# A change to a kernel

A Trainium2 kernel in Tile for eight cores. Each change is traced through the code before it is run; then its result is given, and at the end why.

## The reference

~~~python
import numpy as np
import jax
import jax.numpy as jnp
def _softmax(x, axis=-1):
    return jax.nn.softmax(x, axis=axis)
def _gelu(x):
    return jax.nn.gelu(x, approximate=True)
def _silu(x):
    return jax.nn.silu(x)
def _sigmoid(x):
    return jax.nn.sigmoid(x)
def _layernorm(x, axis=-1, eps=1e-05):
    m = jnp.mean(x, axis=axis, keepdims=True)
    v = jnp.var(x, axis=axis, keepdims=True)
    return (x - m) / jnp.sqrt(v + eps)
def _scatter_add(tgt, idx, src, axis=0):
    return tgt.at[idx].add(src)
def _segment_sum(src, seg, n):
    return jax.ops.segment_sum(src, seg, n)
kernel_name = 'mk_flamingo_gated_d1_seqx_r4_2f8323'
def setup_float32(seed: int=0):
    np.random.seed(seed)
    _w = jnp.asarray
    def _rec_inputs():
        import jax
        import jax.numpy as jnp
        _rk = jax.random.key(0)
        x = -7.109e-05 + 0.9999 * jax.random.normal(jax.random.fold_in(_rk, 1), (16, 128, 1024), jnp.float32)
        _lenS = 128 - jax.random.randint(jax.random.fold_in(_rk, 7), (16,), 0, max(1, 128 // 4) + 1, jnp.int32)
        _lenS2 = 128 - jax.random.randint(jax.random.fold_in(_rk, 8), (16,), 0, max(1, 128 // 4) + 1, jnp.int32)
        _ctx_4096P = jax.random.normal(jax.random.fold_in(_rk, 11), (16, 16, 1024), jnp.float32)
        _ctx_4096c = jax.random.dirichlet(jax.random.fold_in(_rk, 511), 0.3 * jnp.ones((16,), jnp.float32), (16, 128))
        _ctx_4096t = jnp.einsum('bsk,bkd->bsd', _ctx_4096c, _ctx_4096P)
        _ctx_4096t = _ctx_4096t * jax.lax.rsqrt(jnp.mean(jnp.square(_ctx_4096t)) + 1e-12) * 0.953939
        ctx_4096 = -2.6191e-05 + 0.999952 * (_ctx_4096t + 0.3 * jax.random.normal(jax.random.fold_in(_rk, 611), (16, 128, 1024), jnp.float32))
        _g = jax.random.normal(jax.random.fold_in(_rk, 9001), (2, 1), jnp.float32)
        _g = jnp.sign(_g) * jnp.maximum(jnp.abs(_g), 1.0) + (_g == 0) * 1.0
        g_xattn = _g[0]
        g_ffn = _g[1]
        return (x, ctx_4096, g_xattn, g_ffn)
    x, ctx_4096, g_xattn, g_ffn = _rec_inputs()
    def _L0_xattn_setup():
        import jax, jax.numpy as jnp
        import numpy as np
        TEXT_DIM = 1024
        FEATURE_DIM = 1024
        def _xavier_uniform(key, shape):
            fan_in, fan_out = (shape[1], shape[0])
            limit = float(np.sqrt(6.0 / (fan_in + fan_out)))
            return jax.random.uniform(key, shape, jnp.float32, -limit, limit)
        key = jax.random.key(0)
        k1, k2, k3, k4 = jax.random.split(key, 4)
        text = jax.random.normal(k1, (8, 512, TEXT_DIM), jnp.float32)
        features = jax.random.normal(k2, (8, 144, FEATURE_DIM), jnp.float32)
        Wq = _xavier_uniform(k3, (FEATURE_DIM, TEXT_DIM))
        bq = jnp.zeros((FEATURE_DIM,), jnp.float32)
        Wk = _xavier_uniform(k4, (FEATURE_DIM, FEATURE_DIM))
        bk = jnp.zeros((FEATURE_DIM,), jnp.float32)
        return {'text': text, 'features': features, 'Wq': Wq, 'bq': bq, 'Wk': Wk, 'bk': bk}
    _L0_xattn_all = _L0_xattn_setup()
    _L0_xattn_in = {k: v for k, v in _L0_xattn_all.items() if k in ('Wq', 'bq', 'Wk', 'bk')}
    del _L0_xattn_all
    def _L0_ffn_setup():
        import jax, jax.numpy as jnp
        import numpy as np
        IN_F = 1024
        OUT_F = 1024
        RANK = 8
        NUM_EXPERTS = 64
        TOP_K = 16
        ROUTER_DIM = 16
        ALPHA = 32
        SCALING = ALPHA / TOP_K
        BOTTLENECK = NUM_EXPERTS * RANK
        key = jax.random.key(0)
        ks = jax.random.split(key, 5)
        x = jax.random.normal(ks[0], (4, 1024, IN_F), dtype=jnp.float32)
        bound_a = float(np.sqrt(6.0 / IN_F))
        A_w = jax.random.uniform(ks[1], (BOTTLENECK, IN_F), jnp.float32, -bound_a, bound_a)
        B_w = jax.random.normal(ks[2], (OUT_F, BOTTLENECK), dtype=jnp.float32) * 0.02
        Wq_w = jax.random.normal(ks[3], (ROUTER_DIM, IN_F), dtype=jnp.float32) * 0.02
        keys = jax.random.normal(ks[4], (NUM_EXPERTS, ROUTER_DIM), dtype=jnp.float32) * 0.01
        return {'x': x, 'A_w': A_w, 'B_w': B_w, 'Wq_w': Wq_w, 'keys': keys}
    _L0_ffn_all = _L0_ffn_setup()
    _L0_ffn_in = {k: v for k, v in _L0_ffn_all.items() if k in ('A_w', 'B_w', 'Wq_w', 'keys')}
    del _L0_ffn_all
    return {'x': x, 'ctx_4096': ctx_4096, 'g_xattn': g_xattn, 'g_ffn': g_ffn, 'L0_xattn_Wq': _L0_xattn_in['Wq'], 'L0_xattn_bq': _L0_xattn_in['bq'], 'L0_xattn_Wk': _L0_xattn_in['Wk'], 'L0_xattn_bk': _L0_xattn_in['bk'], 'L0_ffn_A_w': _L0_ffn_in['A_w'], 'L0_ffn_B_w': _L0_ffn_in['B_w'], 'L0_ffn_Wq_w': _L0_ffn_in['Wq_w'], 'L0_ffn_keys': _L0_ffn_in['keys']}
def reference_float32(x, ctx_4096, g_xattn, g_ffn, L0_xattn_Wq, L0_xattn_bq, L0_xattn_Wk, L0_xattn_bk, L0_ffn_A_w, L0_ffn_B_w, L0_ffn_Wq_w, L0_ffn_keys):
    import jax
    import jax.numpy as jnp
    def _L0_xattn_ref(text, features, Wq, bq, Wk, bk):
        import jax, jax.numpy as jnp
        import numpy as np
        TEXT_DIM = 1024
        FEATURE_DIM = 1024
        def _xavier_uniform(key, shape):
            fan_in, fan_out = (shape[1], shape[0])
            limit = float(np.sqrt(6.0 / (fan_in + fan_out)))
            return jax.random.uniform(key, shape, jnp.float32, -limit, limit)
        Q = jnp.einsum('btx,dx->btd', text, Wq) + bq
        K = jnp.einsum('bpx,dx->bpd', features, Wk) + bk
        scale = 1.0 / jnp.sqrt(jnp.asarray(K.shape[-1], K.dtype))
        scores = jnp.einsum('btd,bpd->btp', Q, K) * scale
        attn = jax.nn.softmax(scores, axis=-1)
        attended = jnp.einsum('btp,bpd->btd', attn, features)
        return attended
    def _L0_ffn_ref(x, A_w, B_w, Wq_w, keys):
        import jax, jax.numpy as jnp
        import numpy as np
        IN_F = 1024
        OUT_F = 1024
        RANK = 8
        NUM_EXPERTS = 64
        TOP_K = 16
        ROUTER_DIM = 16
        ALPHA = 32
        SCALING = ALPHA / TOP_K
        BOTTLENECK = NUM_EXPERTS * RANK
        q = jnp.einsum('bsd,rd->bsr', x, Wq_w)
        scores = jnp.einsum('bsr,er->bse', q, keys)
        top_vals, top_idx = jax.lax.top_k(scores, TOP_K)
        top_w = jax.nn.softmax(top_vals, axis=-1)
        gate = jnp.sum(jax.nn.one_hot(top_idx, NUM_EXPERTS, dtype=top_w.dtype) * top_w[..., None], axis=-2)
        z = jnp.einsum('bsd,nd->bsn', x, A_w)
        z = z.reshape(*z.shape[:-1], NUM_EXPERTS, RANK)
        z_gated = (z * gate[..., None]).reshape(*z.shape[:-2], BOTTLENECK)
        out = jnp.einsum('bsn,on->bso', z_gated, B_w) * SCALING
        return out
    x = x + jnp.tanh(g_xattn[0]) * _L0_xattn_ref(_layernorm(x, axis=-1), ctx_4096, L0_xattn_Wq, L0_xattn_bq, L0_xattn_Wk, L0_xattn_bk)
    x = x + jnp.tanh(g_ffn[0]) * _L0_ffn_ref(_layernorm(x, axis=-1), L0_ffn_A_w, L0_ffn_B_w, L0_ffn_Wq_w, L0_ffn_keys)
    return x
_drawn_inputs = setup_float32
def setup_float32(seed=0):
    import zlib
    import numpy as np
    out = dict(_drawn_inputs(seed))
    spreads = {'L0_xattn_bq': (0.0, 0.52), 'L0_xattn_bk': (0.0, 0.8)}
    factors = {}
    for name, (base, spread) in spreads.items():
        noise = np.random.default_rng([zlib.crc32(name.encode()), seed]).standard_normal(out[name].shape)
        drawn = base * np.exp(spread * noise) if base else spread * noise
        out[name] = jnp.asarray(drawn.astype(out[name].dtype))
    for name, factor in factors.items():
        out[name] = (out[name] * factor).astype(out[name].dtype)
    return out
def setup_inputs():
    return {k: jnp.asarray(v).astype(jnp.bfloat16) for k, v in setup_float32(0).items()}
def reference(**inputs):
    out = reference_float32(**{k: v.astype(jnp.float32) for k, v in inputs.items()})
    return jax.tree.map(lambda v: v.astype(jnp.bfloat16), out)
~~~

## The kernel

This version passes the check below.

~~~python
import concourse.bass as bass
from concourse import mybir
from concourse.libnrt import (
    PhysicalAddress,
    get_dma_mask_from_physical,
    logical_to_physical_core_id,
)
from concourse.masks import make_identity
BF = mybir.dt.bfloat16
F32 = mybir.dt.float32
AF = mybir.ActivationFunctionType
OP = mybir.AluOpType
AX = mybir.AxisListType
EPS = 1e-5
NEG = -3.0e38
ALL8 = ("core_a", "core_b", "hbm")
def input_shard_spec():
    return {
        "x": (ALL8, None, None),
        "ctx_4096": (ALL8, None, None),
        "L0_xattn_Wq": (None, ("core_a", "core_b")),
        "L0_xattn_Wk": (None, "hbm"),
        "L0_ffn_A_w": (ALL8, None),
        "L0_ffn_B_w": (ALL8, None),
    }
def _to_rank0(arm):
    rank = arm.logical % 8
    me = int(arm) % 128
    dst = logical_to_physical_core_id(arm.logical - rank, arm.node_id_4, trn_type="TRN2")
    pa = PhysicalAddress.from_phys(dst)
    return rank, pa, get_dma_mask_from_physical(me, dst)
def kernel(tc, ins, outs):
    nc = tc.nc
    x, ctx = ins["x"], ins["ctx_4096"]
    Wq, Wk = ins["L0_xattn_Wq"], ins["L0_xattn_Wk"]
    bq = ins["L0_xattn_bq"]
    A, B = ins["L0_ffn_A_w"], ins["L0_ffn_B_w"]
    Wr, keys = ins["L0_ffn_Wq_w"], ins["L0_ffn_keys"]
    gx, gf = ins["g_xattn"], ins["g_ffn"]
    out = outs[0]
    GROUPS = [list(range(8))]
    RUNS = [((1, 3), (3, 6), (6, 8)), ((1, 3), (3, 6), (6, 8)), ((1, 3), (3, 6), (6, 8)), ((1, 3), (3, 6), (6, 8))]
    with (
        tc.sbuf_pool(name="main", bufs=1) as sb,
        tc.sbuf_pool(name="work", bufs=2) as wk,
        tc.psum_pool(name="ps", bufs=4) as ps,
        tc.psum_pool(name="acc", bufs=1) as pacc,
    ):
        m_cols = (128, 128, 256)
        mall = [sb.tile([128, 8, 2 * n + n // 128], BF, name=f"mall{j}") for j, n in enumerate(m_cols)]
        wall_a = sb.tile([128, 8, 512], BF, name="wall_a")
        wall_b = sb.tile([128, 8, 512], BF, name="wall_b")
        gat = [
            [sb.tile([128, hi - lo, 512], BF, name=f"gat{p}_{lo}") for lo, hi in RUNS[p]] for p in range(4)
        ]
        wq_sb = sb.tile([128, 8, 256], BF, name="wq_sb")
        wk_sb = [sb.tile([128, 8, 256], BF, name=f"wk_sb{c}") for c in range(2)]
        bq_sb = sb.tile([128, 8], BF, name="bq_sb")
        xs = [sb.tile([128, 1024], BF, name=f"xs{b}") for b in range(2)]
        cs = [sb.tile([128, 1024], BF, name=f"cs{b}") for b in range(2)]
        a_sb = sb.tile([64, 1024], BF, name="a_sb")
        b_sb = sb.tile([128, 512], BF, name="b_sb")
        wr_sb = sb.tile([16, 1024], BF, name="wr_sb")
        key_sb = sb.tile([64, 16], BF, name="key_sb")
        g_sb = sb.tile([128, 2], BF, name="g_sb")
        wq_v = Wq.rearrange("(p k) c -> p k c", k=8)
        wk_v = Wk.rearrange("(p k) c -> p k c", k=8)
        k_lo, k_hi = slice(0, 4), slice(4, 8)
        nc.sync.dma_start(wk_sb[0][:, k_lo, :], wk_v[:, k_lo, 0:256])
        nc.scalar.dma_start(wq_sb[:, k_lo, :], wq_v[:, k_lo, :])
        nc.sync.dma_start(wk_sb[0][:, k_hi, :], wk_v[:, k_hi, 0:256])
        nc.scalar.dma_start(wq_sb[:, k_hi, :], wq_v[:, k_hi, :])
        nc.scalar.dma_start(bq_sb[:], bq.rearrange("(p k) -> p k", k=8))
        nc.sync.dma_start(xs[0][:], x[0])
        nc.sync.dma_start(wk_sb[1][:, k_lo, :], wk_v[:, k_lo, 256:512])
        nc.sync.dma_start(wk_sb[1][:, k_hi, :], wk_v[:, k_hi, 256:512])
        nc.sync.dma_start(xs[1][:], x[1])
        nc.scalar.preload_act_table_set("natural_log_exp_and_others")
        nc.sync.dma_start(wr_sb[:], Wr[:, :])
        nc.sync.dma_start(key_sb[:], keys[:, :])
        nc.sync.dma_start(g_sb[:, 0:1], gx[:].partition_broadcast(128))
        nc.sync.dma_start(g_sb[:, 1:2], gf[:].partition_broadcast(128))
        warm = sb.tile([128, 512], BF, name="warm")
        nc.vector.memset(warm[:], 0.0)
        eps_t = sb.tile([128, 1], F32, name="eps_t")
        nc.vector.memset(eps_t[:], EPS)
        ident = sb.tile([128, 128], BF, name="ident")
        make_identity(nc, ident[:])
        x2p = [[pacc.tile([128, 512], F32, name=f"x2_{b}{h}") for h in range(2)] for b in range(2)]
        with tc.collective(
            replica_groups=GROUPS,
            shared_outs=[t[:] for t in (*mall, wall_a, wall_b, *(t for g in gat for t in g))],
            sems=17,
        ) as cc:
            s_m, s_wa, s_wb = cc.sems[0:3], cc.sems[3], cc.sems[4]
            s_g = [cc.sems[5 + 3 * p : 8 + 3 * p] for p in range(4)]
            def clear_banks():
                for i in range(7):
                    b, h = divmod(i % 4, 2)
                    nc.tensor.matmul(x2p[b][h][:], warm[:, 0:128], warm[:], start=True, stop=True)
            def keep_warm(n):
                pw = ps.tile([128, 512], F32, name="pw", tag="ps")
                for _ in range(n):
                    nc.tensor.matmul(pw[:], warm[:, 0:128], warm[:], start=True, stop=True)
            def m_acc(c, i):
                return x2p[0][0][:, i * 256 : (i + 1) * 256] if c == 0 else x2p[1][i][:, 0:256]
            def m_mm(c, k0, k1):
                for k in range(k0, k1):
                    for i in range(2):
                        nc.tensor.matmul(
                            m_acc(c, i), wq_sb[:, k, i * 128 : (i + 1) * 128], wk_sb[c][:, k, :],
                            start=False, stop=(k == 7), skip_group_check=True,
                        )
            def m_send(j):
                c, n = (0, 128) if j < 2 else (1, 256)
                c0 = 128 * j if j < 2 else 0
                mine = sb.tile([128, 2 * n + n // 128], BF, name=f"mine{j}")
                pu = ps.tile([128, 2], F32, name=f"pu{j}", tag="ps")
                for y in range(n // 128):
                    for k in range(8):
                        nc.tensor.matmul(
                            pu[:, y : y + 1], wk_sb[c][:, k, c0 + y * 128 : c0 + (y + 1) * 128], bq_sb[:, k : k + 1],
                            start=(k == 0), stop=(k == 7),
                        )
                if c == 0:
                    nc.scalar.copy(
                        mine[:, 0:256].rearrange("p (i n) -> p i n", i=2),
                        x2p[0][0][:].rearrange("p (i n) -> p i n", i=2)[:, :, c0 : c0 + 128],
                    )
                else:
                    for i in range(2):
                        nc.scalar.copy(mine[:, i * 256 : (i + 1) * 256], m_acc(c, i))
                nc.scalar.mul(mine[:, 2 * n : 2 * n + n // 128], pu[:, 0 : n // 128], 1.0 / 32)
                inc = cc.remote_dma_broadcast_einops(mall[j][:], mine[:], remote_sem=s_m[j], repeat="R p f -> S p R f")
                cc.wait_inc(s_m[j], inc, acquire=[mall[j][:]])
            xnT = sb.tile([128, 8, 2, 128], BF, name="xnT")
            rstd1 = [sb.tile([128, 1], F32, name=f"rstd1_{b}") for b in range(2)]
            h1 = [sb.tile([128, 1], F32, name=f"hl_{b}") for b in range(2)]
            st1 = [sb.tile([128, 2, 6], F32, name=f"st{b}") for b in range(2)]
            mv1 = [sb.tile([128, 2], F32, name=f"mv{b}") for b in range(2)]
            xn = [sb.tile([128, 1024], BF, name=f"xn{b}") for b in range(2)]
            def ln1_stats(b, h):
                nc.vector.bn_stats(st1[b][:, h, :], xs[b][:, h * 512 : (h + 1) * 512])
            def ln1_rstd(b):
                nc.vector.bn_aggr(mv1[b][:], st1[b][:].rearrange("p a b -> p (a b)"))
                ln = wk.tile([128, 1], F32, name="ln")
                nc.scalar.activation(ln[:], mv1[b][:, 1:2], AF.Ln, bias=eps_t[:])
                nc.scalar.activation(rstd1[b][:], ln[:], AF.Exp, scale=-0.5)
                nc.scalar.mul(h1[b][:], ln[:], 0.5)
            def ln1_xn(b):
                nc.vector.tensor_scalar(xn[b][:], xs[b][:], mv1[b][:, 0:1], rstd1[b][:], OP.subtract, OP.mult)
            def xn_trans(b):
                px = [ps.tile([128, 4, 128], BF, name=f"px{j}", tag="ps") for j in range(2)]
                for k in range(8):
                    nc.tensor.transpose(px[k // 4][:, k % 4, :], xn[b][:, k * 128 : (k + 1) * 128], ident[:])
                nc.vector.tensor_copy(xnT[:, 0:4, b, :], px[0][:])
                (nc.vector.tensor_copy if b else nc.scalar.copy)(xnT[:, 4:8, b, :], px[1][:])
            wm_a = sb.tile([128, 512], BF, name="wm_a")
            wm_b = sb.tile([128, 512], BF, name="wm_b")
            asum = sb.tile([64, 1], F32, name="asum")
            ac = sb.tile([64, 1024], BF, name="ac")
            def a_sum():
                nc.scalar.activation(ac[:], a_sb[:], AF.Identity, accum_out=asum[:])
            def a_center():
                nc.vector.tensor_scalar(asum[:], asum[:], 1.0 / 1024, None, OP.mult)
                nc.vector.tensor_scalar(ac[:], a_sb[:], asum[:], None, OP.subtract)
            def a_share():
                pa = ps.tile([128, 8, 64], BF, name="pa", tag="ps")
                for k in range(8):
                    nc.tensor.transpose(pa[:, k, :], ac[:, k * 128 : (k + 1) * 128], ident[:64, :64])
                nc.vector.tensor_copy(wm_a[:], pa[:].rearrange("p k n -> p (k n)"))
                inc = cc.remote_dma_broadcast_einops(wall_a[:], wm_a[:], remote_sem=s_wa, repeat="R p f -> S p R f")
                cc.wait_inc(s_wa, inc, acquire=[wall_a[:]])
            def b_share():
                pb = ps.tile([128, 4, 128], BF, name="pb", tag="ps")
                for k in range(4):
                    nc.tensor.transpose(pb[:, k, :], b_sb[:, k * 128 : (k + 1) * 128], ident[:])
                nc.scalar.mul(wm_b[:], pb[:].rearrange("p k n -> p (k n)"), tg[:, 1:2])
            def b_send():
                inc = cc.remote_dma_broadcast_einops(wall_b[:], wm_b[:], remote_sem=s_wb, repeat="R p f -> S p R f")
                cc.wait_inc(s_wb, inc, acquire=[wall_b[:]])
            gT = sb.tile([128, 8, 256], BF, name="gT")
            uf = [sb.tile([128, 2, n // 128], F32, name=f"uf{j}") for j, n in enumerate(m_cols)]
            flip = [0]
            def g_tile(h, yy, b, act=None, bank=None):
                j, y2 = (yy, 0) if yy < 2 else (2, yy - 2)
                fresh = bank is not None
                if fresh:
                    c0 = 256 + h * 128
                    pg = x2p[1][bank][:, c0 : c0 + 128]
                else:
                    pg = ps.tile([128, 128], F32, name="pg", tag="ps")[:]
                for k in range(8):
                    ab, i = divmod(k, 2)
                    c0 = i * m_cols[j] + y2 * 128
                    nc.tensor.matmul(
                        pg, mall[j][:, ab * 2 + h, c0 : c0 + 128], xnT[:, k, b, :],
                        start=(k == 0 and not fresh), stop=(k == 7), skip_group_check=fresh,
                    )
                dst = gT[:, h * 4 + yy, b * 128 : (b + 1) * 128]
                flip[0] ^= 1
                if act is not None:
                    flip[0] = act
                if flip[0]:
                    nc.scalar.activation(dst, pg, AF.Identity, bias=uf[j][:, h, y2 : y2 + 1], scale=1.0 / 32)
                else:
                    nc.vector.tensor_scalar(dst, pg, 1.0 / 32, uf[j][:, h, y2 : y2 + 1], OP.mult, OP.add)
            T = [dict(), dict()]
            cT = sb.tile([128, 8, 2, 128], BF, name="cT")
            def c_trans(b):
                T[b]["pc"] = pc = [ps.tile([128, 4, 128], BF, name=f"pc{j}", tag="ps") for j in range(2)]
                for k in range(8):
                    nc.tensor.transpose(pc[k // 4][:, k % 4, :], cs[b][:, k * 128 : (k + 1) * 128], ident[:])
            def c_evac(b):
                nc.vector.tensor_copy(cT[:, 0:4, b, :], T[b]["pc"][0][:])
                nc.scalar.copy(cT[:, 4:8, b, :], T[b]["pc"][1][:])
            tg = sb.tile([128, 2], F32, name="tg")
            tgr = [sb.tile([128, 1], F32, name=f"tgr{b}") for b in range(2)]
            def gates():
                neg1 = sb.tile([128, 2], F32, name="neg1")
                nc.gpsimd.memset(neg1[:], -1.0)
                nc.gpsimd.tensor_scalar(tg[:], g_sb[:], 40.0, None, OP.min)
                nc.scalar.activation(tg[:], tg[:], AF.Exp, scale=2.0)
                nc.gpsimd.tensor_scalar(tg[:], tg[:], 1.0, None, OP.add)
                nc.gpsimd.tensor_tensor(tg[:], tg[:], neg1[:], OP.pow)
                nc.gpsimd.tensor_scalar(tg[:], tg[:], -2.0, 1.0, OP.mult, OP.add)
                for b in range(2):
                    nc.gpsimd.tensor_scalar(tgr[b][:], tg[:, 0:1], rstd1[b][:], None, OP.mult)
                nc.gpsimd.tensor_scalar(tg[:, 1:2], tg[:, 1:2], 2.0, None, OP.mult)
            rsum = sb.tile([16, 1], F32, name="rsum")
            wrc = sb.tile([16, 1024], BF, name="wrc")
            keyT = sb.tile([16, 64], BF, name="keyT")
            wrT = sb.tile([128, 8, 64], BF, name="wrT")
            def router_sum():
                nc.scalar.activation(wrc[:], wr_sb[:], AF.Identity, accum_out=rsum[:])
            def router_weights():
                nc.gpsimd.tensor_scalar(rsum[:], rsum[:], 1.0 / 1024, None, OP.mult)
                nc.gpsimd.tensor_scalar(wrc[:], wr_sb[:], rsum[:], None, OP.subtract)
            def router_keys():
                pk = ps.tile([16, 64], BF, name="pk", tag="ps")
                nc.tensor.transpose(pk[:], key_sb[:], ident[:64, :64])
                nc.vector.tensor_copy(keyT[:], pk[:])
            def router_weights_mm():
                pr = ps.tile([128, 8, 64], F32, name="pr", tag="ps")
                for k in range(8):
                    nc.tensor.matmul(pr[:, k, :], wrc[:, k * 128 : (k + 1) * 128], keyT[:], start=True, stop=True)
                nc.scalar.copy(wrT[:], pr[:])
            def scores(b):
                d = T[b]
                d["pS"] = pS = ps.tile([128, 128], F32, name="pS", tag="ps")
                for n, k in enumerate((0, 4, 1, 5, 2, 6, 3, 7)):
                    nc.tensor.matmul(
                        pS[:], gT[:, k, b * 128 : (b + 1) * 128], cT[:, k, b, :], start=(n == 0), stop=(n == 7)
                    )
            def row_max(b):
                T[b]["nmx"] = nmx = wk.tile([128, 1], F32, name="nmx")
                nc.vector.reduce_max(nmx[:], T[b]["pS"][:], axis=AX.X, negate=True)
            def softmax(b):
                d = T[b]
                nmx = d["nmx"]
                P = wk.tile([128, 128], BF, name="P")
                rs = wk.tile([128, 1], F32, name="rs")
                nc.scalar.activation(P[:], d["pS"][:], AF.Exp, bias=nmx[:], accum_out=rs[:])
                ri = wk.tile([128, 1], F32, name="ri")
                nc.vector.reciprocal(ri[:], rs[:])
                d["Pn"] = Pn = [wk.tile([128, 128], BF, name=f"Pn{j}") for j in range(2)]
                for j in (1, 0):
                    nc.vector.tensor_scalar(Pn[j][:], P[:], ri[:], tg[:, 0:1] if j else tgr[b][:], OP.mult, OP.mult)
            def x_part(b, h, eng):
                copy = nc.scalar.copy if eng == "act" else nc.vector.tensor_copy
                copy(x2p[b][h][:], xs[b][:, h * 512 : (h + 1) * 512])
            def p_trans(b):
                d = T[b]
                d["PT"] = PT = [wk.tile([128, 128], BF, name=f"PT{j}") for j in range(2)]
                for j in (1, 0):
                    pT = ps.tile([128, 128], BF, name="pT", tag="ps")
                    nc.tensor.transpose(pT[:], d["Pn"][j][:], ident[:])
                    nc.vector.tensor_copy(PT[j][:], pT[:])
            def y_mm(b, h):
                d = T[b]
                if not h:
                    d["yT"] = wk.tile([128, 8, 128], BF, name="yT")
                yT, hs = d["yT"], slice(h * 4, h * 4 + 4)
                pt = ps.tile([128, 4, 128], F32, name="pt", tag="ps")
                for k in range(4):
                    c0 = (h * 4 + k) * 128
                    nc.tensor.matmul(pt[:, k, :], ident[:], xnT[:, h * 4 + k, b, :], start=True, stop=False)
                    nc.tensor.matmul(pt[:, k, :], cs[b][:, c0 : c0 + 128], d["PT"][0][:], start=False, stop=True)
                nc.scalar.copy(yT[:, hs, :], pt[:])
            def x2_mm(b):
                for h in range(2):
                    nc.tensor.matmul(
                        x2p[b][h][:], T[b]["PT"][1][:], cs[b][:, h * 512 : (h + 1) * 512],
                        start=False, stop=True, skip_group_check=True,
                    )
            def stats2(b):
                d = T[b]
                st2 = wk.tile([128, 2, 6], F32, name="st2")
                for h in range(2):
                    nc.vector.bn_stats(st2[:, h, :], x2p[b][h][:])
                mv2 = wk.tile([128, 2], F32, name="mv2")
                ln2 = wk.tile([128, 1], F32, name="ln2")
                d["f"] = f = wk.tile([128, 1], F32, name="f")
                nc.vector.bn_aggr(mv2[:], st2[:].rearrange("p a b -> p (a b)"))
                nc.scalar.activation(ln2[:], mv2[:, 1:2], AF.Ln, bias=eps_t[:])
                nc.scalar.activation(f[:], ln2[:], AF.Exp, scale=-0.5, bias=h1[b][:])
            def ctx_router():
                pC = ps.tile([128, 64], F32, name="pC", tag="ps")
                for k in range(8):
                    nc.tensor.matmul(pC[:], cT[:, k, 1, :], wrT[:, k, :], start=(k == 0), stop=(k == 7))
                T[1]["cr"] = cr = sb.tile([128, 64], BF, name="cr")
                nc.vector.tensor_copy(cr[:], pC[:])
            def x_router():
                T[1]["pR"] = pR = x2p[0][0][:, 0:64]
                for k in range(8):
                    nc.tensor.matmul(
                        pR, xnT[:, k, 1, :], wrT[:, k, :], start=(k == 0), stop=False, skip_group_check=True
                    )
            def p_router():
                nc.tensor.matmul(
                    T[1]["pR"], T[1]["PT"][0][:], T[1]["cr"][:], start=False, stop=True, skip_group_check=True
                )
            def router_mm(b):
                d = T[b]
                pR = ps.tile([128, 64], F32, name="pR", tag="ps")[:]
                d["pR"] = pR
                for k in range(8):
                    nc.tensor.matmul(pR, d["yT"][:, k, :], wrT[:, k, :], start=(k == 0), stop=(k == 7))
            def top16(b):
                d = T[b]
                pR, f = d["pR"], d["f"]
                m8 = wk.tile([128, 2, 8], F32, name="m8")
                r2 = wk.tile([128, 64], F32, name="r2")
                d["r3"] = r3 = wk.tile([128, 64], F32, name="r3")
                d["nb"] = nb = wk.tile([128, 1], F32, name="nb")
                nc.vector.max(m8[:, 0, :], pR)
                nc.vector.match_replace(r2[:], m8[:, 0, :], pR, NEG)
                nc.vector.max(m8[:, 1, :], r2[:])
                nc.vector.tensor_scalar(nb[:], m8[:, 0, 0:1], f[:], -1.0, OP.mult, OP.mult)
                nc.vector.match_replace(r3[:], m8[:, 1, :], r2[:], NEG)
            def zmm(b):
                d = T[b]
                d["pz"] = []
                for e0 in (0, 4):
                    pz = ps.tile([128, 32, 8], F32, name="pz", tag="ps")
                    d["pz"].append(pz)
                    for k in range(8):
                        nc.tensor.matmul(
                            pz[:].rearrange("p e r -> p (e r)"),
                            d["yT"][:, k, :], wall_a[:, e0 : e0 + 4, k * 64 : (k + 1) * 64],
                            start=(k == 0), stop=(k == 7),
                        )
            def gate_exp(b):
                d = T[b]
                d["e"] = e = wk.tile([128, 64], F32, name="e")
                nc.scalar.activation(e[:], d["pR"], AF.Exp, bias=d["nb"][:], scale=d["f"][:])
            def gate(b):
                d = T[b]
                ge = wk.tile([128, 64], F32, name="ge")
                gs = wk.tile([128, 1], F32, name="gs")
                nc.vector.scalar_tensor_tensor(ge[:], d["r3"][:], -1.0e38, d["e"][:], OP.is_lt, OP.mult, accum_out=gs[:])
                gi = wk.tile([128, 1], F32, name="gi")
                nc.vector.reciprocal(gi[:], gs[:])
                nc.vector.tensor_scalar(gi[:], gi[:], d["f"][:], None, OP.mult)
                d["zg"] = zg = [wk.tile([128, 32, 8], BF, name=f"zg{j}") for j in range(2)]
                for j in range(2):
                    es = slice(32 * j, 32 * j + 32)
                    nc.vector.scalar_tensor_tensor(
                        zg[j][:], d["pz"][j][:], gi[:],
                        ge[:, es].unsqueeze(2).to_broadcast([128, 32, 8]), OP.mult, OP.mult,
                    )
            def gate_trans(b):
                d = T[b]
                d["zT"] = zT = [wk.tile([128, 2, 128], BF, name=f"zT{j}") for j in range(2)]
                for j in range(2):
                    pq = ps.tile([128, 2, 128], BF, name="pq", tag="ps")
                    zf = d["zg"][j][:].rearrange("p e r -> p (e r)")
                    for k in range(2):
                        nc.tensor.transpose(pq[:, k, :], zf[:, k * 128 : (k + 1) * 128], ident[:])
                    if j:
                        nc.vector.tensor_copy(zT[j][:], pq[:])
                    else:
                        nc.scalar.copy(zT[j][:], pq[:])
            def out_mm(b, h, k0=0, k1=4):
                d = T[b]
                for k in range(k0, k1):
                    nc.tensor.matmul(
                        x2p[b][h][:], d["zT"][k // 2][:, k % 2, :],
                        wall_b[:, 4 * h : 4 * h + 4, k * 128 : (k + 1) * 128],
                        start=False, stop=(k == 3), skip_group_check=True,
                    )
            def send(b, h):
                d, p = T[b], 2 * b + h
                r = sb.tile([128, 512], BF, name=f"res{p}")
                d[f"res{h}"] = r
                if b and h:
                    nc.vector.tensor_copy(r[:], x2p[b][h][:])
                else:
                    nc.scalar.copy(r[:], x2p[b][h][:])
                for arm in tc.SwitchCoreId([mybir.EngineType.Pool]):
                    rank, pa_, mask = _to_rank0(arm)
                    if rank:
                        g = next(i for i, (lo, hi) in enumerate(RUNS[p]) if lo <= rank < hi)
                        cc.remote_dma(
                            gat[p][g][:, rank - RUNS[p][g][0], :], r[:], remote_sem=s_g[p][g],
                            pid=pa_.pnc, routing_id=pa_.rid, dma_engine_mask=mask,
                        )
                    else:
                        for (lo, hi), sem, t in zip(RUNS[p], s_g[p], gat[p]):
                            total = 0
                            for q in range(lo, hi):
                                src = logical_to_physical_core_id(arm.logical + q, arm.node_id_4, trn_type="TRN2")
                                total += bin(get_dma_mask_from_physical(src, int(arm) % 128)).count("1")
                            cc.wait_inc(sem, total, acquire=[t[:]])
            ov = out.rearrange("(r b) t d -> b t r d", b=2)
            def store(b, h, first=0, last=4):
                p, hs = 2 * b + h, slice(h * 512, (h + 1) * 512)
                for g in range(first, last):
                    if g == 0:
                        nc.sync.dma_start(out[b][:, hs], T[b][f"res{h}"][:])
                    else:
                        lo, hi = RUNS[p][g - 1]
                        nc.sync.dma_start(
                            ov[b, :, lo:hi, hs], gat[p][g - 1][:], cond=(pid == 0), bounds_check="skip_entire_dma"
                        )
            L0 = ((0, 0), (1, 0), (0, 1), (1, 1))
            L1 = ((0, 2), (1, 2), (0, 3), (1, 3))
            with tc.manual_schedule():
                clear_banks()
                m_mm(0, 0, 8)
                ln1_stats(0, 0)
                ln1_stats(0, 1)
                m_send(0)
                m_send(1)
                nc.gpsimd.memset(a_sb[0:1, 0:1], 0.0)
                nc.sync.dma_start(a_sb[:], A[:, :])
                pid = nc.sync.partition_id()
                ln1_rstd(0)
                m_mm(1, 0, 8)
                ln1_xn(0)
                m_send(2)
                for b in range(2):
                    nc.gpsimd.memset(cs[b][0:1, 0:1], 0.0)
                    nc.sync.dma_start(cs[b][:], ctx[b])
                nc.gpsimd.memset(b_sb[0:1, 0:1], 0.0)
                nc.sync.dma_start(b_sb[:], B[:, :])
                ln1_stats(1, 0)
                xn_trans(0)
                nc.vector.tensor_copy(uf[0][:], mall[0][:, 0:2, 256:257])
                ln1_stats(1, 1)
                ln1_rstd(1)
                g_tile(*L0[0], 0, 0)
                nc.vector.tensor_copy(uf[1][:], mall[1][:, 0:2, 256:257])
                ln1_xn(1)
                g_tile(*L0[1], 0, 1)
                a_sum()
                g_tile(*L0[2], 0, 0)
                xn_trans(1)
                a_center()
                gates()
                g_tile(*L0[3], 0, 1)
                g_tile(*L0[0], 1, 1, 0)
                router_sum()
                router_weights()
                a_share()
                router_keys()
                g_tile(*L0[1], 1, 0, 1)
                nc.vector.tensor_copy(uf[2][:], mall[2][:, 0:2, 512:514])
                x_part(0, 0, "dve")
                g_tile(*L1[0], 0, 0)
                g_tile(*L1[1], 0, 1)
                x_part(0, 1, "dve")
                c_trans(0)
                c_evac(0)
                g_tile(*L1[2], 0, 1)
                g_tile(*L1[3], 0, 0)
                b_share()
                b_send()
                scores(0)
                row_max(0)
                softmax(0)
                g_tile(*L0[2], 1, 0, 1)
                g_tile(*L0[3], 1, 1, 0)
                router_weights_mm()
                p_trans(0)
                nc.vector.memset(x2p[1][1][:, 384:512], 0.0)
                x2_mm(0)
                y_mm(0, 0)
                y_mm(0, 1)
                stats2(0)
                g_tile(*L1[0], 1, 0)
                c_trans(1)
                c_evac(1)
                router_mm(0)
                top16(0)
                zmm(0)
                gate_exp(0)
                x_part(1, 0, "act")
                gate(0)
                g_tile(*L1[1], 1, 1)
                g_tile(*L1[2], 1, 1)
                g_tile(*L1[3], 1, 1, 1)
                ctx_router()
                gate_trans(0)
                scores(1)
                x_part(1, 1, "act")
                row_max(1)
                softmax(1)
                out_mm(0, 0)
                send(0, 0)
                store(0, 0)
                out_mm(0, 1, 0, 2)
                p_trans(1)
                out_mm(0, 1, 2, 3)
                x2_mm(1)
                y_mm(1, 0)
                y_mm(1, 1)
                stats2(1)
                x_router()
                p_router()
                out_mm(0, 1, 3, 4)
                zmm(1)
                top16(1)
                gate_exp(1)
                send(0, 1)
                store(0, 1)
                gate(1)
                gate_trans(1)
                out_mm(1, 0)
                send(1, 0)
                out_mm(1, 1)
                send(1, 1)
                store(1, 0, 0, 2)
                store(1, 1, 0, 1)
                store(1, 0, 2)
                store(1, 1, 1)
~~~

## The check

Each version is built for the chip and then run in the instruction-level simulator with its race detector on. The run must end, and the outputs must be finite and agree with the reference within bounds. A version can fail by a data race, a semaphore race, a deadlock, NaN or inf, wrong values, a read of memory that it has not written, or a refusal by the build. The simulator fills memory that was never written with NaN and refuses most reads of bytes that still belong to an earlier tile. Tile gives a tile its slot at its first write; tiles of one tag take their slots in the order in which the code first writes them, while other ready work may be reordered; a deadlock over slots is found when the kernel is built.

## Change 1, to the kernel above

~~~diff
--- before.py
+++ after.py
@@ -39,7 +39,9 @@
     gx, gf = ins["g_xattn"], ins["g_ffn"]
     out = outs[0]
     GROUPS = [list(range(8))]
-    RUNS = [((1, 3), (3, 6), (6, 8)), ((1, 3), (3, 6), (6, 8)), ((1, 3), (3, 6), (6, 8)), ((1, 3), (3, 6), (6, 8))]
+    HEAD = ((1, 3, 1), (3, 6, 1), (6, 8, 1))
+    TAIL = ((1, 2, 1), (2, 5, 2), (3, 6, 2), (6, 8, 1))
+    RUNS = [[range(*g) for g in gs] for gs in (HEAD, HEAD, TAIL, TAIL)]
     with (
         tc.sbuf_pool(name="main", bufs=1) as sb,
         tc.sbuf_pool(name="work", bufs=2) as wk,
@@ -51,7 +53,7 @@
         wall_a = sb.tile([128, 8, 512], BF, name="wall_a")
         wall_b = sb.tile([128, 8, 512], BF, name="wall_b")
         gat = [
-            [sb.tile([128, hi - lo, 512], BF, name=f"gat{p}_{lo}") for lo, hi in RUNS[p]] for p in range(4)
+            [sb.tile([128, len(g), 512], BF, name=f"gat{p}_{g[0]}") for g in RUNS[p]] for p in range(4)
         ]
         wq_sb = sb.tile([128, 8, 256], BF, name="wq_sb")
         wk_sb = [sb.tile([128, 8, 256], BF, name=f"wk_sb{c}") for c in range(2)]
@@ -90,10 +92,10 @@
         with tc.collective(
             replica_groups=GROUPS,
             shared_outs=[t[:] for t in (*mall, wall_a, wall_b, *(t for g in gat for t in g))],
-            sems=17,
+            sems=19,
         ) as cc:
             s_m, s_wa, s_wb = cc.sems[0:3], cc.sems[3], cc.sems[4]
-            s_g = [cc.sems[5 + 3 * p : 8 + 3 * p] for p in range(4)]
+            s_g = [cc.sems[5:8], cc.sems[8:11], cc.sems[11:15], cc.sems[15:19]]
             def clear_banks():
                 for i in range(7):
                     b, h = divmod(i % 4, 2)
@@ -340,14 +342,12 @@
                 nc.vector.match_replace(r3[:], m8[:, 1, :], r2[:], NEG)
             def zmm(b):
                 d = T[b]
-                d["pz"] = []
-                for e0 in (0, 4):
-                    pz = ps.tile([128, 32, 8], F32, name="pz", tag="ps")
-                    d["pz"].append(pz)
-                    for k in range(8):
+                d["pz"] = [ps.tile([128, 32, 8], F32, name=f"pz{j}", tag="ps") for j in range(2)]
+                for j, ks in ((0, range(4)), (1, range(4)), (0, range(4, 8)), (1, range(4, 8))):
+                    for k in ks:
                         nc.tensor.matmul(
-                            pz[:].rearrange("p e r -> p (e r)"),
-                            d["yT"][:, k, :], wall_a[:, e0 : e0 + 4, k * 64 : (k + 1) * 64],
+                            d["pz"][j][:].rearrange("p e r -> p (e r)"),
+                            d["yT"][:, k, :], wall_a[:, 4 * j : 4 * j + 4, k * 64 : (k + 1) * 64],
                             start=(k == 0), stop=(k == 7),
                         )
             def gate_exp(b):
@@ -400,28 +400,28 @@
                 for arm in tc.SwitchCoreId([mybir.EngineType.Pool]):
                     rank, pa_, mask = _to_rank0(arm)
                     if rank:
-                        g = next(i for i, (lo, hi) in enumerate(RUNS[p]) if lo <= rank < hi)
+                        g = next(i for i, run in enumerate(RUNS[p]) if rank in run)
                         cc.remote_dma(
-                            gat[p][g][:, rank - RUNS[p][g][0], :], r[:], remote_sem=s_g[p][g],
+                            gat[p][g][:, RUNS[p][g].index(rank), :], r[:], remote_sem=s_g[p][g],
                             pid=pa_.pnc, routing_id=pa_.rid, dma_engine_mask=mask,
                         )
                     else:
-                        for (lo, hi), sem, t in zip(RUNS[p], s_g[p], gat[p]):
+                        for run, sem, t in zip(RUNS[p], s_g[p], gat[p]):
                             total = 0
-                            for q in range(lo, hi):
+                            for q in run:
                                 src = logical_to_physical_core_id(arm.logical + q, arm.node_id_4, trn_type="TRN2")
                                 total += bin(get_dma_mask_from_physical(src, int(arm) % 128)).count("1")
                             cc.wait_inc(sem, total, acquire=[t[:]])
             ov = out.rearrange("(r b) t d -> b t r d", b=2)
-            def store(b, h, first=0, last=4):
+            def store(b, h, first=0, last=5):
                 p, hs = 2 * b + h, slice(h * 512, (h + 1) * 512)
-                for g in range(first, last):
+                for g in range(first, min(last, 1 + len(RUNS[p]))):
                     if g == 0:
                         nc.sync.dma_start(out[b][:, hs], T[b][f"res{h}"][:])
                     else:
-                        lo, hi = RUNS[p][g - 1]
+                        run = RUNS[p][g - 1]
                         nc.sync.dma_start(
-                            ov[b, :, lo:hi, hs], gat[p][g - 1][:], cond=(pid == 0), bounds_check="skip_entire_dma"
+                            ov[b, :, run[0] : run[-1] + 1 : run.step, hs], gat[p][g - 1][:], cond=(pid == 0), bounds_check="skip_entire_dma"
                         )
             L0 = ((0, 0), (1, 0), (0, 1), (1, 1))
             L1 = ((0, 2), (1, 2), (0, 3), (1, 3))
@@ -455,16 +455,16 @@
                 g_tile(*L0[1], 0, 1)
                 a_sum()
                 g_tile(*L0[2], 0, 0)
+                g_tile(*L0[3], 0, 1)
                 xn_trans(1)
                 a_center()
                 gates()
-                g_tile(*L0[3], 0, 1)
+                router_keys()
                 g_tile(*L0[0], 1, 1, 0)
                 router_sum()
                 router_weights()
+                g_tile(*L0[1], 1, 0, 1)
                 a_share()
-                router_keys()
-                g_tile(*L0[1], 1, 0, 1)
                 nc.vector.tensor_copy(uf[2][:], mall[2][:, 0:2, 512:514])
                 x_part(0, 0, "dve")
                 g_tile(*L1[0], 0, 0)
@@ -478,11 +478,11 @@
                 b_send()
                 scores(0)
                 row_max(0)
+                g_tile(*L0[2], 1, 0, 1)
                 softmax(0)
-                g_tile(*L0[2], 1, 0, 1)
                 g_tile(*L0[3], 1, 1, 0)
+                p_trans(0)
                 router_weights_mm()
-                p_trans(0)
                 nc.vector.memset(x2p[1][1][:, 384:512], 0.0)
                 x2_mm(0)
                 y_mm(0, 0)
@@ -513,24 +513,24 @@
                 p_trans(1)
                 out_mm(0, 1, 2, 3)
                 x2_mm(1)
+                out_mm(0, 1, 3, 4)
+                send(0, 1)
+                store(0, 1)
                 y_mm(1, 0)
+                stats2(1)
                 y_mm(1, 1)
-                stats2(1)
                 x_router()
                 p_router()
-                out_mm(0, 1, 3, 4)
                 zmm(1)
                 top16(1)
                 gate_exp(1)
-                send(0, 1)
-                store(0, 1)
                 gate(1)
                 gate_trans(1)
                 out_mm(1, 0)
                 send(1, 0)
                 out_mm(1, 1)
                 send(1, 1)
-                store(1, 0, 0, 2)
+                store(1, 0, 0, 3)
                 store(1, 1, 0, 1)
-                store(1, 0, 2)
+                store(1, 0, 3)
                 store(1, 1, 1)
~~~

### Trace

1. The hunks, in the diff's order.
 - `RUNS` becomes lists of ranges. HEAD serves p=0,1 and TAIL serves p=2,3.
 - `gat` tiles take `len(g)` rows and the name `g[0]`.
 - `sems` goes from 17 to 19, and `s_g` is sliced by hand.
 - `zmm` allocates `pz0` and `pz1` (tag `ps`) together and runs k in two halves alternately.
 - `send` and `store` index through the ranges. The DRAM slice gains a step, and `last` defaults to 5.
 - First schedule hunk: `g_tile(*L0[3], 0, 1)` and `router_keys` move up, and `a_share` moves down one tile.
 - Second: one `g_tile` goes before `softmax(0)`, and `p_trans(0)` before `router_weights_mm`.
 - Third: the last k of `out_mm(0,1)`, `send(0,1)` and `store(0,1)` move up. `stats2(1)` goes between the two `y_mm(1,·)`, and the final stores are resplit.

2. Do the ranges cover every sender once? HEAD gives {1,2}, {3,4,5}, {6,7}. TAIL gives range(1,2)={1}, range(2,5,2)={2,4}, range(3,6,2)={3,5}, range(6,8)={6,7}. Ranks 1 to 7 appear once in each. TAIL lengths 1+2+2+2 give 7 rows, as do HEAD's 2+3+2, so SBUF does not grow. TAIL names such as `gat2_1`, `gat2_2`, `gat2_3`, `gat2_6` are distinct.

3. Do semaphores overlap or miscount? Indices 0–2 are `s_m`, 3 `s_wa`, 4 `s_wb`, then [5:8], [8:11], [11:15], [15:19], so index 18 is the last of 19. Each list has as many entries as its runs, so `zip` drops nothing. For p=2, rank 4 gets `g=1` and `index(4)=1`, writes `gat[2][1][:,1,:]` and raises `s_g[2][1]`. Rank 0 sums the mask bits for q=2 and q=4 on that semaphore and acquires that same tile. Rank 5 gets g=2, row 1; rank 1 gets g=0, row 0; rank 7 gets g=3, row 1. No semaphore is shared by two sends, so each total is met only by its own sources.

4. Do the strided stores land properly? For range(2,5,2) the slice is `2:5:2`, rows 2 and 4. For range(3,6,2) it is `3:6:2`, rows 3 and 5. For range(1,2) it is `1:2:1`. The shapes are [128,2,512] or [128,1,512] on both sides, and the last dimension stays contiguous at 512. The step lies on the DRAM side, so the partition rule for SBUF operands is untouched. The pairs {2,4} and {3,5} interleave but share no element.

5. Is every group stored once? For HEAD, `min(5, 1+3)` gives g=0..3. For p=2, `store(1,0,0,3)` gives g=0,1,2 and `store(1,0,3)` gives 3,4. For p=3, `store(1,1,0,1)` gives 0 and `store(1,1,1)` gives 1..4. Each follows the `send` that defines `res` and acquires its `gat` tile. The waits sit in a Pool switch, and no later Pool computation feeds what the other ranks send. No cycle forms between cores.

6. `zmm`: two groups are now open at once. Does one `start` clear the other? The Trainium skill's PSUM page states that `first_mm` clears the bits of the whole 2 KiB bank on the quadrants written. `pz0` is 32·8·4 = 1024 bytes and padded to a bank, so `pz0` and `pz1` hold different banks. The order is pz0 k0–3, pz1 k0–3, pz0 k4–7, pz1 k4–7. Start comes at k=0 and stop at k=7 of each, and no k is lost. `4*j : 4*j+4` gives 0:4 and 4:8, as `e0` did, and `gate` reads `d["pz"][j]` in that order.

7. Slots of `ps`, four in all. At `zmm(0)` the live tiles are pR, pz0 and pz1, and the next `pg` takes the fourth. pR ends at `gate_exp(0)`; pz0 and pz1 end at `gate(0)`, which on DVE comes before the next tiles' evacuations. In the tail pR lies in `x2p[0][0]`, so the two `pt` and two `pz` fit. Each `pt` is freed by an ACT copy that depends only on earlier PE work.

8. First schedule hunk. `L0[3]` = (1,1) with b=0 reads `xnT[:, k, 0, :]`, written by `xn_trans(0)`, plus `mall[1]` and `uf[1]`, both set earlier. The `flip` sequence is 1,0,1,0 as before, so this tile's evacuation is on DVE before the `xn_trans(1)` copies, in the same relative order as PE. `router_keys` needs only `key_sb` and `ident`. The fresh tiles for b=1 follow `xn_trans(1)`. `a_share` still follows `a_center`, and nothing between reads `wall_a`.

9. Do the fresh tiles still start on zeros? `(*L0[0],1,1,0)` uses `x2p[1][0][:,256:384]`, and `(*L0[1],1,0,1)` uses `x2p[1][1][:,384:512]`. `clear_banks` writes zero over whole banks and sets the bits, while `m_mm(1)` touches only 0:256 with `start=False`. No other tensor write reaches those columns first.

10. Second schedule hunk. `(*L0[2],1,0,1)` writes `x2p[1][1][:,256:384]` and evacuates on DVE, after `row_max` and before the `reciprocal`. It does not depend on softmax, so DVE cannot stall on itself. `p_trans(0)` takes two slots, emptied by DVE, and `pr` is emptied on ACT after the `L0[3]` evacuation. `wrT` is first read by `router_mm(0)`, still later. The memset of columns 384:512 follows the evacuation of `L0[1]`.

11. Third hunk. Is `x2p[0][1]` complete when sent? `out_mm(0,1)` runs k=0,1, then 2, then 3 with `start=False`, and the copy in `send(0,1)` follows. Does `x_router`'s `start=True` harm it? It clears bank `x2p[0][0]`, whose result `send(0,0)` already copied out. That write-after-read in a tracked tile is ordered by Tile.

12. `stats2(1)` reads `x2p[1][h]` after `x2_mm(1)`. On ACT the order is the yT first half, Ln, Exp, then the yT second half. Ln needs DVE's `bn_aggr`, which needs only PE work already issued. `f` exists before `top16(1)`. The `wk` tag `f` has two buffers for two batches.

13. Weighing: no trace reaches a failure. The riskiest new access is the pair of strided stores of interleaved rows into `out`. `ov[b, :, run[0] : run[-1] + 1 : run.step, hs]` gives disjoint rows of matching shape. The paired `pz` groups close on separate banks. A pass is forecast, with the remaining doubt on how stepped slices and interleaved DRAM rows are handled.

Verdict before the run: it passes the check (chance of passing: 88 in 100).

### Result

The version passed the check.

## Why change 1 passed

A near version gave wrong values:

~~~text
AssertionError: relative error 1.778179e-01 > 2e-2
assert 0.17781785056249463 < 0.02
~~~

From that version to this one:

~~~diff
--- before.py
+++ after.py
@@ -531,4 +531,6 @@
                 out_mm(1, 1)
                 send(1, 1)
-                store(1, 0)
+                store(1, 0, 0, 3)
+                store(1, 1, 0, 1)
+                store(1, 0, 3)
                 store(1, 1, 1)
~~~

The easiest place to break was the resplit of the last stores. Each `send` fills a `res` tile and the remote `gat` groups, but `out` receives only what some `store` call names. For p=3, TAIL has four runs, so g runs 0 to 4: `store(1, 1, 0, 1)` writes g=0, this core's own half, and `store(1, 1, 1)` writes g=1 to 4. For p=2, `store(1, 0, 0, 3)` and `store(1, 0, 3)` cover 0 to 2 and 3 to 4.

The near version had `store(1, 0)` and `store(1, 1, 1)` but no call with g=0 for p=3, so `out[1][:, 512:1024]` on the core was never written. On rank 0 that is half of one batch of sixteen, 1/32 of the result. If those elements read as zero and energy is spread evenly, the relative error is near sqrt(1/32) = 0.1768, against the reported 0.1778. That the unwritten part reads as zero is likely, as the message names no element. The rule comes from the code: every group index must appear in at least one `store`.

On a chip. No chip run of this version is shown, and a pass in the simulator leaves that open.

The trace in hindsight. The forecast was right. Step 5 decided it by counting g=0 and 1..4 for p=3. It also says "The waits sit in a Pool switch"; `cc.wait_inc` here only declares counts and executes nothing, and the later stores of `gat` wait. Step 8 is false in "The `flip` sequence is 1,0,1,0" and "evacuation is on DVE": the fourth argument is `act`, giving 0,1,0,1, so `g_tile(*L0[3], 0, 1)` evacuates on ACT. Step 7's "on DVE comes before the next tiles' evacuations" misplaces them: `g_tile(*L1[1], 1, 1)` and the two after it have `act=1`, ACT. Neither slip alters the result. The pass settles step 13's doubt about stepped slices and interleaved rows in the simulator.

To carry over. When a final store is split into index ranges, list the group indices of every call per tile and check that each, the core's own group 0 included, appears at least once.
